# A change to a kernel

A Trainium2 kernel in raw Bass. Each change is traced through the code before it is run; then its result is given, and at the end why.

## The inputs

From the reference program:

~~~python
kernel_name = 'mk_gps_d2_gnn_r32_1842f0'
~~~

The reference program's inputs, by name, type and shape:

~~~text
x: float32 [625, 1024]
src: int32 [10625]
dst: int32 [10625]
edge_weight: float32 [10625]
L0_gnn_W: float32 [1024, 1024]
L0_mix_gamma1: float32 [1024]
L0_mix_beta1: float32 [1024]
L0_mix_wq: float32 [1024, 16, 64]
L0_mix_wk: float32 [1024, 16, 64]
L0_mix_wv: float32 [1024, 16, 64]
L0_mix_wo: float32 [16, 64, 1024]
L0_mix_w1: float32 [1024, 128]
L0_mix_b1: float32 [128]
L0_mix_w2: float32 [128, 1024]
L0_mix_b2: float32 [1024]
L0_ffn_gate_w: float32 [1024, 8]
L0_ffn_gate_up_w: float32 [8, 1024, 128]
L0_ffn_down_w: float32 [8, 64, 1024]
L1_gnn_rms_w: float32 [1024]
L1_gnn_W_down: float32 [1024, 256]
L1_gnn_Wl: float32 [256, 256]
L1_gnn_Wr: float32 [256, 256]
L1_gnn_att: float32 [4, 64]
L1_gnn_W_up: float32 [256, 1024]
L1_mix_Wq: float32 [1024, 1024]
L1_mix_Wk: float32 [1024, 1024]
L1_mix_Wv: float32 [1024, 1024]
L1_mix_Wo: float32 [1024, 1024]
L1_mix_bo: float32 [1024]
L1_mix_proj: float32 [266, 64]
L1_ffn_gate_w: float32 [16, 1024]
L1_ffn_We1: float32 [16, 511, 1024]
L1_ffn_be1: float32 [16, 511]
L1_ffn_We3: float32 [16, 511, 1024]
L1_ffn_be3: float32 [16, 511]
L1_ffn_We2: float32 [16, 1023, 512]
L1_ffn_be2: float32 [16, 1023]
L1_ffn_Ws1: float32 [1023, 1024]
L1_ffn_bs1: float32 [1023]
L1_ffn_Ws3: float32 [1023, 1024]
L1_ffn_bs3: float32 [1023]
L1_ffn_Ws2: float32 [1023, 1024]
L1_ffn_bs2: float32 [1023]
~~~

## The kernel

This version passes the check below. Parts that the changes do not touch are left out, as marked.

~~~python
from contextlib import ExitStack
import concourse.bass as bass
from concourse import mybir
F32 = mybir.dt.float32
BF16 = mybir.dt.bfloat16
F32R = mybir.dt.float32r
F16 = mybir.dt.float16
I32 = mybir.dt.int32
ACT = mybir.ActivationFunctionType
ALU = mybir.AluOpType
AX = mybir.AxisListType
P = 128
# ... lines 13 to 17 left out
HALF = 512
# ... lines 19 to 27 left out
BLK = 128
NBLK = (2 * N + NE1 * (BLK - 1)) // BLK
# ... lines 30 to 36 left out
    def mark(self, ins, by=1):
# ... lines 38 to 52 left out
class Ring:
    def __init__(self, banks, filled, emptied):
        self.banks, self.filled, self.emptied = banks, filled, emptied
        self.made = self.taken = 0
    def produce(self, pe):
        if self.made >= len(self.banks):
            pe.wait_ge(self.emptied, self.made - len(self.banks) + 1)
        self.made += 1
        return self.banks[(self.made - 1) % len(self.banks)]
    def consume(self, eng):
        self.taken += 1
        eng.wait_ge(self.filled, self.taken)
        return self.banks[(self.taken - 1) % len(self.banks)]
# ... lines 66 to 68 left out
class Weights:
# ... lines 70 to 85 left out
    def free(self, sem, value):
        self.freed.append((sem, value))
# ... lines 88 to 94 left out
def gps_kernel(nc, a, out):
    ctx = ExitStack()
    with ctx:
        def sem(name):
            return ctx.enter_context(nc.semaphore(name))
        def sb(name, shape, dt=F32, scope=ctx):
            return scope.enter_context(nc.sbuf_tensor(name, shape, dt))
# ... lines 102 to 113 left out
        token_d = dram("token_d", (AHEAD * BLK, 2), I32)
        routed_d = dram("routed_d", (2 * N + AHEAD * BLK, D))
# ... lines 116 to 126 left out
        banks = [ctx.enter_context(nc.psum_tensor(f"bank{i}", [P, HALF], F32)) for i in range(8)]
        d_filled, d_emptied = sem("d_filled"), sem("d_emptied")
        s_filled, s_emptied = sem("s_filled"), sem("s_emptied")
        dring = Ring(banks[0:4], d_filled, d_emptied)
        sring = Ring(banks[4:8], s_filled, s_emptied)
# ... lines 132 to 182 left out
        def dve_add_to_res(v, beside=None):
            for n, (t, cols, bank) in enumerate(rows_tiles(v)):
# ... lines 185 to 200 left out
        def pe_keep_busy(pe, n):
            sring.wait_empty(pe)
            for _ in range(n):
                pe.matmul(banks[7][:, 0:P], ones[:], ones[:], start=True, stop=True)
        def pe_transposes(pe, src, chunks=K):
            for k in range(chunks):
# ... lines 207 to 210 left out
                ins.then_inc(ring.filled, 1)
            for g in range(chunks // 4):
# ... lines 213 to 217 left out
                ins.then_inc(ring.filled, 1)
# ... lines 219 to 235 left out
        def pe_gemm_rows(pe, act_t, halves=2, chunks=K, beside=None):
            for h in range(halves):
                w = wt.take(pe)
                for t in range(T):
# ... lines 240 to 244 left out
                    if t == T - 1:
                        wt.free(dring.filled, dring.made)
                    if beside:
                        beside(h * T + t)
        def pe_gemm_cols(pe, act_t, halves=2, chunks=K, ring=dring):
            for h in range(halves):
                w = wt.take(pe)
                for m in range(4):
                    for at, n in TOKEN_PIECES:
# ... lines 254 to 257 left out
                        ins.then_inc(ring.filled, 1)
                wt.free(ring.filled, ring.made)
        def pe_gemm_slot(pe, act_t, chunks):
# ... lines 261 to 269 left out
            wt.free(dring.filled, dring.made)
# ... lines 271 to 334 left out
        with nc.Block() as block:
# ... lines 336 to 475 left out
            def _(v):
# ... lines 477 to 486 left out
                for n, (t, cols, bank) in enumerate(rows_tiles(v)):
# ... lines 488 to 492 left out
                for n, (m, cols, bank) in enumerate(cols_tiles(v)):
# ... lines 494 to 527 left out
            def _(s):
                def load_rows(c):
                    for k, row in enumerate((pid_d, a["edge_w"])):
# ... lines 531 to 584 left out
        with nc.Block() as block:
            @block.tensor
            def _(pe):
# ... lines 588 to 616 left out
                wt.free(dring.filled, dring.made)
# ... lines 618 to 732 left out
        with nc.Block() as block:
# ... lines 734 to 779 left out
            def _(s):
# ... lines 781 to 785 left out
                for t in range(T):
                    silu_done.mark(s.activation(sg[:, t, :].rearrange("r (e c) -> r e c", c=FF0),
                                                gu[:, t, :].rearrange("r (e c) -> r e c", c=2 * FF0)[:, :, 0:FF0],
                                                ACT.Silu))
# ... lines 790 to 809 left out
        with nc.Block() as block:
            @block.tensor
            def _(pe):
# ... lines 813 to 835 left out
                wt.free(dring.filled, dring.made)
# ... lines 837 to 991 left out
        with nc.Block() as block:
# ... lines 993 to 1019 left out
            def _(pe):
# ... lines 1021 to 1052 left out
                for u in range(UNITS + Q_LAG + 3):
                    h, t, p0 = u // T, u % T, DH * (u // T % 2)
                    if u < UNITS:
                        if u >= 1:
                            pe.wait_ge(hsem["k_exp"], u)
                        pe.matmul(banks[0][0:R, 0:M], k1_t[p0:p0 + DH, h // 2, tok(t)], proj[p0:p0 + DH, :],
                                  start=True, stop=True).then_inc(hsem["k_prod"], 1)
                    q = u - Q_LAG
                    if 0 <= q < UNITS:
# ... lines 1062 to 1064 left out
                        pe.matmul(banks[1 + q % 2][0:R, 0:M], q1_t[p0:p0 + DH, h // 2, tok(t)], proj[p0:p0 + DH, :],
                                  start=True, stop=True).then_inc(hsem["q_prod"], 1)
                    k = u - 1
                    if 0 <= k < UNITS:
# ... lines 1069 to 1073 left out
                        for c, (m0, m) in enumerate(CH):
                            ins = pe.matmul(banks[4 + h % 2][0:m, c * WIDE:(c + 1) * WIDE], kf[:, k % 2, m0:m0 + m],
# ... lines 1076 to 1079 left out
                    if 0 <= q < UNITS:
# ... lines 1081 to 1087 left out
                        for c, (m0, m) in enumerate(CH):
                            ins = pe.matmul(banks[6 + h % 2][0:R, at:at + 2 * (DH + 1)], qf_t[0:m, q % 2, c, :],
# ... lines 1090 to 1093 left out
                    if 0 <= q < UNITS:
# ... lines 1095 to 1099 left out
                        for c in range(3):
                            ins = pe.transpose(banks[3][0:MC, c * R:(c + 1) * R], qf[:, q % 2, c * MC:(c + 1) * MC],
# ... lines 1102 to 1136 left out
            def _(v):
# ... lines 1138 to 1153 left out
                for n, (t, cols, bank) in enumerate(rows_tiles(v)):
# ... lines 1155 to 1192 left out
                for u in range(UNITS + Q_LAG + 4):
                    q = u - Q_LAG
                    if 0 <= q < UNITS:
                        h, t = q // T, q % T
                        v.wait_ge(hsem["q_prod"], q + 1)
                        dve_step.mark(v.tensor_reduce(q_top[:, q % 2, 0:1], banks[1 + q % 2][0:R, 0:M], AX.X, ALU.max))
# ... lines 1199 to 1202 left out
                    if 0 <= q < UNITS and q % T == T - 1:
                        h = q // T
                        v.wait_ge(hsem["q_used"], q + 1)
                        rows_o = banks[6 + h % 2][0:R, 0:T * (DH + 1)].rearrange("r (t d) -> r t d", d=DH + 1)
# ... lines 1207 to 1212 left out
                    if 0 <= k < UNITS and k % T == T - 1:
# ... lines 1214 to 1217 left out
                        for c, (m0, m) in enumerate(CH):
                            ins = v.tensor_copy(context[0:m, h % 2, c, 0:DH + 1],
                                                banks[4 + h % 2][0:m, c * WIDE:c * WIDE + DH + 1])
# ... lines 1221 to 1248 left out
                for n, (t, cols, bank) in enumerate(rows_tiles(v)):
# ... lines 1250 to 1263 left out
            def _(s):
# ... lines 1265 to 1268 left out
                for side, buf in enumerate((q1_t, k1_t)):
# ... lines 1270 to 1275 left out
                for u in range(UNITS + Q_LAG + 2):
                    if u < UNITS:
# ... lines 1278 to 1281 left out
                        s.activation(kf[:, u % 2, :], banks[0][0:R, 0:M], ACT.Exp, bias=neg_k[:, t, h:h + 1])\
                            .then_inc(hsem["k_exp"], 1)
                    q = u - Q_LAG - 2
                    if 0 <= q < UNITS:
# ... lines 1286 to 1288 left out
                        turned = banks[3][0:MC, 0:3 * R].rearrange("p (c r) -> p c r", r=R)
# ... lines 1290 to 1296 left out
                    if 0 <= q < UNITS:
# ... lines 1298 to 1302 left out
                        s.activation(qf[:, q % 2, 0:M], banks[1 + q % 2][0:R, 0:M], ACT.Exp, bias=q_top[:, q % 2, 1:2])\
# ... lines 1304 to 1376 left out
        earlier = sb("earlier", [P, P], scope=s12)
        before = sb("before", [R, T + 1, NE1], scope=s12)
# ... lines 1379 to 1401 left out
        with nc.Block() as block:
            @block.tensor
            def _(pe):
# ... lines 1405 to 1410 left out
                for m in range(4 * 2):
# ... lines 1412 to 1420 left out
                    if m % 4 == 3:
                        wt.free(sring.filled, sring.made)
# ... lines 1423 to 1440 left out
            def _(v):
# ... lines 1442 to 1459 left out
                for n in range(1, -(-N // BLK)):
                    step(v.scalar_tensor_tensor(out=blocks[:], in0=count[:], scalar=float(n * BLK), in1=blocks[:],
# ... lines 1462 to 1469 left out
                step(v.scalar_tensor_tensor(out=pos[:], in0=blocks[:].unsqueeze(1).to_broadcast([R, T, NE1]),
                                            scalar=float(BLK), in1=pos[:], op0=ALU.mult, op1=ALU.add))
                for n, (scale, shift) in enumerate(((-1.0, FAR), (1.0, 1.0))):
# ... lines 1473 to 1490 left out
                for n, (m, cols, bank) in enumerate(cols_tiles(v)):
# ... lines 1492 to 1505 left out
            def _(s):
# ... lines 1507 to 1509 left out
                for m in range(K):
                    for at, n in TOKEN_PIECES:
                        bank = sring.consume(s)
                        s.activation(hid_t[:, m, at:at + n], bank[:, 0:n], ACT.Silu, bias=bs13[:, 0, m:m + 1])\
# ... lines 1514 to 1520 left out
            def _(pool):
                pool_rank(pool, r1, NE1)
                pool_step.mark(pool.memset(earlier[:], 0.0))
                pool_step.mark(pool.memset(no_node[:, :, 0], 0))
                pool_step.mark(pool.memset(sq_sum[:], 0.0))
                after(pool, pool_step)
                ffn_consts.mark(pool.affine_select(out=earlier[:], in_=earlier[:], compare_op=ALU.is_ge, fill=1.0,
                                                   base=0, pattern=[[-1, P]], channel_multiplier=1))
                for n in range(2):
                    for place in range(2):
                        ffn_consts.mark(pool.iota(node_id[:, n, :, place], [[R, T]], base=n * place * N,
                                                  channel_multiplier=1))
                ffn_consts.mark(pool.iota(no_node[:, :, 1], [[1, AHEAD]], base=2 * N, channel_multiplier=AHEAD))
                ffn_consts.mark(pool.iota(blk_i[:], [[1, AHEAD]], base=0, channel_multiplier=0))
                after(pool, ffn_consts)
                pool.dma_start(token_d.rearrange("(p j) o -> p (j o)", p=BLK),
                               no_node[:].rearrange("p j o -> p (j o)")).then_inc(tokens_out, 16)
                pool.wait_ge(slots_made, 1)
                pool.wait_ge(tokens_out, 16)
                after(pool, ffn_consts)
                for n in range(2):
                    for t in range(T):
                        pool.indirect_dma_start(
                            out=token_d, out_offset=bass.IndirectOffsetOnAxis(ap=slot_i[:, n, t:t + 1], axis=0),
                            in_=node_id[:, n, t, :], in_offset=None).then_inc(tokens_out, 16)
                n = 0
                for m in range(K):
                    for at, cols in TOKEN_PIECES:
                        n += 1
                        pool.wait_ge(units_made, n)
                        pool_step.mark(pool.tensor_tensor(hid_sq[:, at:at + cols], hid_t[:, m, at:at + cols],
                                                          hid_t[:, m, at:at + cols], ALU.mult))
                        after(pool, pool_step)
                        pool.tensor_tensor(sq_sum[:, at:at + cols], sq_sum[:, at:at + cols],
                                           hid_sq[:, at:at + cols], ALU.add).then_inc(squares_made, 1)
                        pool.wait_ge(squares_made, n)
                pool.wait_ge(tokens_out, 16 * (2 * T + 1))
                pool.dma_start(node_of[:], token_d.rearrange("(j p) o -> p j o", p=BLK),
                               allow_slow_non_contiguous=True).then_inc(nodes_in, 16)
                pool.wait_ge(nodes_in, 16)
            @block.sync
            def _(sp):
                sp.dma_start(gate16[:], a["gate16"]).then_inc(ffn_in, 16)
                sp.dma_start(bs13[:, 0, :], a["L1_bs1"]).then_inc(ffn_in, 16)
                sp.dma_start(bs13[:, 1, :], a["L1_bs3"]).then_inc(ffn_in, 16)
                sp.dma_start(bs2_b[:], a["L1_bs2"].to_broadcast([R, D])).then_inc(ffn_in, 16)
                sp.wait_ge(normed.sem, normed.n)
                sp.dma_start(xn3_d.rearrange("(t p) d -> p t d", p=R), shared[:]).then_inc(xn3_out, 16)
                wt.issue(sp)
                sp.wait_ge(slots_made, 1)
                for j in range(2):
                    expert = sp.value_load(expert_i[0:1, j:j + 1], min_val=0, max_val=NE1 - 1)
                    for m in range(3):
                        sp.wait_ge(*wt.freed[len(wt.sources) - SLOTS_W + 3 * j + m])
                        load_expert(sp, expert, m, 3 * j + m)
        s12.close()
        s13 = scope()
        picked = sb("picked", [P, 2, D], scope=s13)
        picked_t = sb("picked_t", [P, 2, K, BLK], scope=s13)
        gate_t = sb("gate_t", [P, 2, 4, BLK], scope=s13)
        unit_t = sb("unit_t", [P, 2, 4, BLK], scope=s13)
        unit_sq = sb("unit_sq", [P, 4, BLK], scope=s13)
        row_sq = sb("row_sq", [P, BLK], scope=s13)
        unit_step = sem("unit_step")
        index_of = sb("index_of", [P, 2], I32, scope=s13)
        place_of = sb("place_of", [P, 2], I32, scope=s13)
        place_ready, gather_ready = sem("place_ready"), sem("gather_ready")
        unit_sum = sb("unit_sum", [1, 2, BLK], scope=s13)
        b13 = sb("b13", [P, 2, 8], scope=s13)
        b2_b = sb("b2_b", [P, 2, D], scope=s13)
        out_rows = sb("out_rows", [P, 2, D], scope=s13)
        squares = sb("squares", [R, D], scope=s13)
        products = sb("products", [R, D], scope=s13)
        small = sb("small", [R, 24, T], scope=s13)
        picks = wring[:].rearrange("p s c -> p (s c)")[0:R, 0:2 * T * D].rearrange("r (n t d) -> r n t d", n=2, t=T)
        picks_in = [sem(f"picks_in_{t}") for t in range(T)]
        squared_rows, rooted = Steps(sem("squared_rows")), Steps(sem("rooted"))
        to_root, tail = Steps(sem("to_root")), Steps(sem("tail"))
        scales_made, first_scaled, second_added = sem("scales_made"), sem("first_scaled"), sem("second_added")
        blocks_done, z_made, res_done, out_in = sem("blocks_done"), sem("z_made"), sem("res_done"), sem("out_in")
        S, TIMES, WT, DOT, E, ROOT, INV, A, Y0, C, TMP, HALVES = (
            slice(0, 3), slice(3, 6), slice(6, 8), slice(8, 10), 10, 11, 12, 13, 14, slice(15, 17), slice(17, 20),
            slice(20, 23))
        bank_g, bank_u, bank_ta, bank_tb, bank_time, bank_o0, bank_o1 = banks[0:7]
        picked_in = [sem("picked_in_0"), sem("picked_in_1")]
        biases_in = [sem("biases_in_0"), sem("biases_in_1")]
        index_copied = sem("index_copied")
        stored = [sem("stored_0"), sem("stored_1")]
        (ta_filled, tb_filled, picked_made, g_filled, u_filled, gates_made, hidden_made, hidden_squared,
# ... lines 1610 to 1615 stand in the diff
                pairs = eng.value_load(pairs_i[0:1, 0:1], min_val=1, max_val=PAIRS)
                body(0, 0, 0, True)
                body(1, 0, 1, True)
                with eng.Fori(1, PAIRS) as i:
                    with eng.If(pairs > i):
                        body(2 * i, i, 0, False)
                        body(2 * i + 1, i, 1, False)
                return pairs
            def load_biases(s, j, parity):
                expert = s.value_load(expert_i[0:1, bass.ds(j, 1)], min_val=0, max_val=NE1 - 1)
                s.dma_start(b13[:, parity, :], bias_rows[bass.ds(expert, 1), :, :]
                            .rearrange("e p c -> (e p) c")).then_inc(biases_in[parity], 16)
                s.dma_start(b2_b[:, parity, :], a["expert_b2"][bass.ds(expert, 1), :].to_broadcast([P, D]))\
                    .then_inc(biases_in[parity], 16)
            @block.tensor
            def _(pe):
                pe_wait_evacuated(pe)
                def transposes(s):
                    for bank, k0, filled in ((bank_ta, 0, ta_filled), (bank_tb, 4, tb_filled)):
                        for k in range(4):
                            ins = pe.transpose(bank[:, k * BLK:(k + 1) * BLK], picked[:, s, (k0 + k) * P:(k0 + k + 1) * P],
                                               ident[:])
                        ins.then_inc(filled, 1)
                def routed(j, i, s, first):
                    pe.wait_ge(picked_made, 2 * j + 2)
# ... lines 1641 to 1660 stand in the diff
                                .then_inc(sums_filled, 1)
                        if c == 0:
                            pe.wait_ge(units_timed, j + 1)
                        for h, bank in enumerate((bank_o0, bank_o1)):
                            ins = pe.matmul(bank[:], unit_t[:, s, c, :], w[:, c * D + h * HALF:c * D + (h + 1) * HALF],
                                            start=(c == 1), stop=(c == 0))
                            if c == 0:
                                ins.then_inc(o_filled, 1)
                pe.wait_ge(picked_in[0], 16)
                transposes(0)
                pair_loop(pe, routed)
                for t in range(T - 1):
                    pe.wait_ge(second_added, t + 1)
                    for h in range(2):
                        cols = slice(h * HALF, (h + 1) * HALF)
                        pe.matmul(banks[2 * t + h][0:R, :], ident[0:R, 0:R], picks[:, 0, t, cols],
                                  start=True, stop=False)
                        ins = pe.matmul(banks[2 * t + h][0:R, :], ident[0:R, 0:R], shared[:, t, cols],
                                        start=False, stop=True)
                    ins.then_inc(z_made, 1)
            @block.vector
            def _(v):
                def evac():
                    return bank_tb[:].rearrange("p (k n) -> p k n", n=BLK)
# ... lines 1685 to 1698 stand in the diff
                        v.wait_ge(sums_filled, j)
                    v.tensor_reduce(row_sq[:], unit_sq[:].rearrange("p c n -> p n c"), AX.X, ALU.add)\
                        .then_inc(hidden_squared, 1)
                    v.wait_ge(tb_filled, j + 2)
                    v.tensor_copy(picked_t[:, 1 - s, 4:8, :], evac()).then_inc(picked_made, 1)
                    v.wait_ge(sums_filled, j + 1)
                    v.tensor_scalar(unit_sum[:, s, :], bank_time[0:1, 0:BLK], 1.0, 1e-6, ALU.add, ALU.max)\
                        .then_inc(sums_clipped, 1)
                    if not first:
                        v.wait_ge(stored[s], 16 * i)
                    for h, bank in enumerate((bank_o0, bank_o1)):
                        v.wait_ge(o_filled, 2 * j + 1 + h)
                        cols = slice(h * HALF, (h + 1) * HALF)
                        v.tensor_tensor(out_rows[:, s, cols], bank[:], b2_b[:, s, cols], ALU.add).then_inc(o_made, 1)
                def step(ins):
                    tail.mark(ins)
                    after(v, tail)
                def root_of(dst, value, halves):
                    v.sem_inc(to_root.sem, 1)
                    to_root.n += 1
                    v.wait_ge(rooted.sem, to_root.n)
                    step(v.reciprocal(halves, dst))
                    step(v.scalar_tensor_tensor(out=halves, in0=value, scalar=0.5, in1=halves, op0=ALU.mult, op1=ALU.mult))
                    step(v.scalar_tensor_tensor(out=dst, in0=dst, scalar=0.5, in1=halves, op0=ALU.mult, op1=ALU.add))
                def inverse_norm(inner):
                    step(v.tensor_scalar(small[:, E, :], inner, 1e-6, None, ALU.max))
                    root_of(small[:, ROOT, :], small[:, E, :], small[:, HALVES.start, :])
                    step(v.reciprocal(small[:, INV, :], small[:, ROOT, :]))
                def tiny(out, in0, in1, op):
                    step(v.tensor_tensor(out, in0, in1, op))
                def fused(out, in0, scalar, in1, op0, op1):
                    step(v.scalar_tensor_tensor(out=out, in0=in0, scalar=scalar, in1=in1, op0=op0, op1=op1))
                pair_loop(v, routed)
                w = w_pick
                t1, t2, t3 = (small[:, TIMES.start + n, :] for n in range(3))
                tmp = [small[:, TMP.start + n, :] for n in range(3)]
                inv, y0 = small[:, INV, :], small[:, Y0, :]
                for t in range(T):
                    v.wait_ge(picks_in[t], 32)
                    tail.mark(v.tensor_tensor_reduce(products[:], picks[:, 0, t, :], picks[:, 1, t, :], 1.0, 0.0,
                                                     ALU.mult, ALU.add, small[:, DOT.start, t:t + 1]))
                    after(v, tail)
                v.wait_ge(squared_rows.sem, 3 * T)
                step(v.tensor_scalar(small[:, S, :], small[:, S, :], 1.0, 1e-6, ALU.add, ALU.max))
                root_of(small[:, TIMES, :], small[:, S, :], small[:, HALVES, :])
                tiny(small[:, WT, :], w[:], small[:, TIMES.start:TIMES.start + 2, :], ALU.mult)
                step(v.tensor_copy(shared[:, :, 0], t3))
                fused(tmp[0], t1, 2.0, w[:, 0, :], ALU.mult, ALU.add)
                tiny(tmp[0], tmp[0], w[:, 0, :], ALU.mult)
                step(v.tensor_scalar(tmp[0], tmp[0], 1.0, None, ALU.add))
                inverse_norm(tmp[0])
                tiny(small[:, A, :], w[:, 0, :], inv, ALU.mult)
                fused(y0, small[:, WT.start, :], 1.0, inv, ALU.add, ALU.mult)
                tiny(tmp[0], y0, t2, ALU.mult)
                tiny(tmp[1], small[:, A, :], small[:, DOT.start, :], ALU.mult)
                tiny(tmp[0], tmp[0], tmp[1], ALU.subtract)
                fused(tmp[0], tmp[0], 2.0, w[:, 1, :], ALU.mult, ALU.add)
                tiny(tmp[0], tmp[0], w[:, 1, :], ALU.mult)
                step(v.tensor_scalar(tmp[0], tmp[0], 1.0, None, ALU.add))
                inverse_norm(tmp[0])
                tiny(small[:, C.start, :], small[:, A, :], inv, ALU.mult)
                v.sem_inc(scales_made, 1)
                tiny(small[:, C.start + 1, :], w[:, 1, :], inv, ALU.mult)
                tiny(y0, y0, small[:, WT.start + 1, :], ALU.add)
                tiny(y0, y0, inv, ALU.mult)
                for t in range(T):
                    v.wait_ge(first_scaled, t + 1)
                    step(v.scalar_tensor_tensor(out=picks[:, 0, t, :], in0=picks[:, 1, t, :],
                                                scalar=small[:, C.start + 1, t:t + 1], in1=picks[:, 0, t, :],
                                                op0=ALU.mult, op1=ALU.add))
                    tail.mark(v.tensor_tensor_reduce(products[:, 1:], picks[:, 0, t, 1:], shared[:, t, 1:], 1.0, 0.0,
                                                     ALU.mult, ALU.add, small[:, DOT.start + 1, t:t + 1]))
                    step(v.tensor_copy(picks[:, 0, t, 0:1], y0[:, t:t + 1]))
                    v.sem_inc(second_added, 1)
                tail.mark(v.tensor_tensor(picks[:, 1, T - 1, :], picks[:, 0, T - 1, :], shared[:, T - 1, :], ALU.add))
                tiny(tmp[0], y0, t3, ALU.mult)
                tiny(tmp[0], tmp[0], small[:, DOT.start + 1, :], ALU.subtract)
                step(v.tensor_scalar(tmp[0], tmp[0], 2.0, 2.0, ALU.mult, ALU.add))
                inverse_norm(tmp[0])
                for t in range(T - 1):
                    v.wait_ge(z_made, t + 1)
                    for h in range(2):
                        cols = slice(h * HALF, (h + 1) * HALF)
                        ins = v.scalar_tensor_tensor(out=res[:, t, cols], in0=banks[2 * t + h][0:R, :],
                                                     scalar=inv[:, t:t + 1], in1=res[:, t, cols],
                                                     op0=ALU.mult, op1=ALU.add)
                    ins.then_inc(res_done, 1)
                v.scalar_tensor_tensor(out=res[:, T - 1, :], in0=picks[:, 1, T - 1, :], scalar=inv[:, T - 1:T],
                                       in1=res[:, T - 1, :], op0=ALU.mult, op1=ALU.add).then_inc(res_done, 1)
            @block.scalar
            def _(s):
                def evac():
                    return bank_ta[:].rearrange("p (k n) -> p k n", n=BLK)
                load_biases(s, 0, 0)
                load_biases(s, 1, 1)
                def square(row, n, t):
                    if squared_rows.n:
                        after(s, squared_rows)
                    squared_rows.mark(s.activation(squares[:], row, ACT.Square, accum_out=small[:, n, t:t + 1]))
                for t in range(T):
                    square(shared[:, t, :], 2, t)
                s.wait_ge(ta_filled, 1)
# ... lines 1801 to 1808 stand in the diff
                    s.wait_ge(ta_filled, j + 2)
                    s.activation(picked_t[:, 1 - p, 0:4, :], evac(), ACT.Copy).then_inc(picked_made, 1)
                    s.wait_ge(sums_clipped, j + 1)
                    s.activation(unit_t[0:1, p, 0, :], unit_sum[:, p, :], ACT.Sqrt).then_inc(units_timed, 1)
                    s.wait_ge(o_made, 2 * j + 2)
                    load_biases(s, j + 2, p)
                pair_loop(s, routed)
                for t in range(T):
                    s.wait_ge(picks_in[t], 32)
                    for n in range(2):
                        square(picks[:, n, t, :], n, t)
                s.wait_ge(to_root.sem, 1)
                rooted.mark(s.activation(small[:, TIMES, :], small[:, S, :], ACT.Sqrt))
                for n in range(2, 5):
                    if n == 4:
                        s.wait_ge(scales_made, 1)
                        for t in range(T):
                            s.activation(picks[:, 0, t, :], picks[:, 0, t, :], ACT.Copy,
                                         scale=small[:, C.start, t:t + 1]).then_inc(first_scaled, 1)
                    s.wait_ge(to_root.sem, n)
                    rooted.mark(s.activation(small[:, ROOT, :], small[:, E, :], ACT.Sqrt))
            @block.gpsimd
            def _(pool):
                def gather(j, s, index):
                    pool.indirect_dma_start(out=picked[:, s, :], out_offset=None, in_=xn3_d,
                                            in_offset=bass.IndirectOffsetOnAxis(ap=index, axis=0))\
                        .then_inc(picked_in[s], 16)
                def routed(j, i, s, first):
                    pool.wait_ge(ta_filled, j + 1)
                    pool.wait_ge(tb_filled, j + 1)
                    pool.wait_ge(nodes_in, 16)
                    pool.tensor_copy(index_of[:, s:s + 1], node_of[:, bass.ds(j + 2, 1), 0]).then_inc(index_copied, 1)
                    if not first:
                        pool.wait_ge(stored[s], 16 * i)
                    pool.tensor_copy(place_of[:, s:s + 1], node_of[:, bass.ds(j, 1), 1]).then_inc(index_copied, 1)
                    pool.wait_ge(index_copied, 2 * j + 2)
                    pool.sem_inc(gather_ready, 1)
                    gather(j + 2, s, index_of[:, s:s + 1])
                    pool.wait_ge(o_made, 2 * j + 2)
                    pool.sem_inc(place_ready, 1)
                    pool.indirect_dma_start(out=routed_d,
                                            out_offset=bass.IndirectOffsetOnAxis(ap=place_of[:, s:s + 1], axis=0),
                                            in_=out_rows[:, s, :], in_offset=None).then_inc(stored[s], 16)
                pool.wait_ge(xn3_out, 16)
                for j in range(2):
                    gather(j, j, node_of[:, j, 0:1])
                pairs = pair_loop(pool, routed)
                for p in range(2):
                    pool.wait_ge(stored[p], pairs * 16)
                    pool.wait_ge(biases_in[p], pairs * 32 + 32)
                    pool.wait_ge(picked_in[p], pairs * 16 + 16)
            @block.sync
            def _(sp):
                def routed(j, i, s, first):
# ... lines 1863 to 1869 stand in the diff
                pairs = pair_loop(sp, routed)
                for p in range(2):
                    sp.wait_ge(stored[p], pairs * 16)
                    sp.sem_inc(blocks_done, 1)
                sp.wait_ge(blocks_done, 2)
                by_token = routed_d[0:2 * N, :].rearrange("(n t p) d -> t p n d", n=2, t=T)
                for t in range(T):
                    for r0, n in ((0, 112), (112, R - 112)):
                        sp.dma_start(picks[r0:r0 + n, :, t, :], by_token[t, r0:r0 + n]).then_inc(picks_in[t], 16)
                for t in range(T):
                    sp.wait_ge(res_done, t + 1)
                    for r0, n in ((0, 112), (112, R - 112)):
                        sp.dma_start(out[t * R + r0:t * R + r0 + n, :], res[r0:r0 + n, t, :]).then_inc(out_in, 16)
                sp.wait_ge(out_in, 32 * T)
        s13.close()
def _slot_rows(w, chunks):
    k, n = w.shape
    return w.reshape(chunks, P, n // HALF, HALF).transpose(2, 1, 0, 3).reshape(n // HALF, P, chunks * HALF)
def _chunked(w):
    k, n = w.shape
    return w.reshape(k // P, P, n).transpose(1, 0, 2).reshape(P, -1)
def _columns(v):
    return v.reshape(-1, P).T
def arrays_of(x, src, dst, edge_weight, **w):
    import numpy as np
    w = {k: np.asarray(v) for k, v in w.items()}
    z = np.zeros
    f = np.float32
    r = {}
    r["x"] = np.asarray(x)
    r["src"] = np.asarray(src).reshape(R, EB)
    r["dst"] = np.asarray(dst).reshape(R, EB)
    r["src_rows"], r["dst_rows"] = r["src"].T, r["dst"].T
    r["edge_w"] = np.asarray(edge_weight).reshape(R, EB).T.reshape(1, EDGES)
    r["L0_W"] = _slot_rows(w["L0_gnn_W"], K)
    for n in ("wq", "wk", "wv", "wo"):
        r[f"L0_{n}"] = _slot_rows(w[f"L0_mix_{n}"].reshape(D, D), K)
    r["L0_mlp"] = np.concatenate([_chunked(w["L0_mix_w1"]), w["L0_mix_w2"]], 1)
    r["gb"] = np.stack([_columns(w["L0_mix_gamma1"]), _columns(w["L0_mix_beta1"]), _columns(w["L1_gnn_rms_w"])], 1)
    r["gate8"] = np.concatenate([_chunked(w["L0_ffn_gate_w"]), z((P, GATE_W - NE0), f)], 1)
    r["gate16"] = np.concatenate([_chunked(w["L1_ffn_gate_w"].T), z((P, GATE_W - NE1), f)], 1)
    r["proj"] = np.concatenate([w["L1_mix_proj"].T] * 2, 0)
    r["L0_b1"] = w["L0_mix_b1"].reshape(P, 1)
    r["L0_b2"] = w["L0_mix_b2"].reshape(1, D)
    r["L0_gate_up"] = _slot_rows(w["L0_ffn_gate_up_w"].transpose(1, 0, 2).reshape(D, D), K)
    r["L0_down"] = _chunked(w["L0_ffn_down_w"].reshape(NE0 * FF0, D))
    r["L1_gnn_in"] = np.concatenate([_chunked(w["L1_gnn_W_down"]), _chunked(w["L1_gnn_Wl"]), _chunked(w["L1_gnn_Wr"])], 1)
    r["att"] = w["L1_gnn_att"].reshape(1, HID)
    r["L1_W_up"] = _chunked(w["L1_gnn_W_up"])
    for n in ("Wq", "Wk", "Wv", "Wo"):
        r[f"L1_{n}"] = _slot_rows(w[f"L1_mix_{n}"], K)
    r["L1_bo"] = w["L1_mix_bo"].reshape(1, D)
    for n in ("Ws1", "Ws3"):
        r[f"L1_{n}"] = _slot_rows(np.concatenate([z((1, D), f), w[f"L1_ffn_{n}"]], 0).T, K)
        b = w[f"L1_ffn_b{n[1:]}"]
        r[f"L1_b{n[1:]}"] = _columns(np.concatenate([z(1, f), b]))
    r["L1_Ws2"] = _slot_rows(np.concatenate([z((1, D), f), w["L1_ffn_Ws2"]], 0).T, K)
    r["L1_bs2"] = np.concatenate([z(1, f), w["L1_ffn_bs2"]]).reshape(1, D)
    e1 = np.concatenate([z((NE1, 1, D), f), w["L1_ffn_We1"]], 1).transpose(0, 2, 1)
    e3 = np.concatenate([z((NE1, 1, D), f), w["L1_ffn_We3"]], 1).transpose(0, 2, 1)
    e2 = np.concatenate([z((NE1, 1, INTER), f), w["L1_ffn_We2"]], 1).transpose(0, 2, 1)
    slots = [e.reshape(NE1, -1, P, e.shape[2]).transpose(0, 2, 1, 3).reshape(NE1, P, 4096) for e in (e1, e3, e2)]
    r["experts"] = np.stack(slots, 1).reshape(NE1 * 3 * P, 4096)
    b1 = np.concatenate([z((NE1, 1), f), w["L1_ffn_be1"]], 1).reshape(NE1, 4, P).transpose(0, 2, 1)
    b3 = np.concatenate([z((NE1, 1), f), w["L1_ffn_be3"]], 1).reshape(NE1, 4, P).transpose(0, 2, 1)
    r["expert_b13"] = np.concatenate([b1, b3], 2).reshape(NE1 * P, 8)
    r["expert_b2"] = np.concatenate([z((NE1, 1), f), w["L1_ffn_be2"]], 1)
    return {k: np.ascontiguousarray(v) for k, v in r.items()}
def kernel(**inputs):
    import concourse.bacc as bacc
    from concourse.bass_utils import run_bass_kernel_spmd
    arrays = {f"in_{k}": v for k, v in arrays_of(**inputs).items()}
    nc = bacc.Bacc("TRN2", target_bir_lowering=False, num_devices=1)
    args = {k[3:]: nc.dram_tensor(k, v.shape, mybir.dt.from_np(v.dtype), kind="ExternalInput").ap()
            for k, v in arrays.items()}
    result = nc.dram_tensor("result", (N, D), F32, kind="ExternalOutput").ap()
    gps_kernel(nc, args, result)
    r = run_bass_kernel_spmd(nc, [arrays], core_ids=[0])
    return r.results[0]["result"]
~~~

## The check

Each version is built for the chip and then run in the instruction-level simulator with its race detector on. The run must end, and the outputs must be finite and agree with the reference within bounds. A version can fail by a data race, a semaphore race, a deadlock, NaN or inf, wrong values, a read of memory that it has not written, or a refusal by the build. The simulator fills memory that was never written with NaN and refuses most reads of bytes that still belong to an earlier tile.

## Change 1, to the kernel above

~~~diff
--- before.py
+++ after.py
@@ -1610,6 +1610,7 @@
          sums_filled, sums_clipped, units_timed, o_filled, o_made) = (sem("routed_" + n) for n in (
              "ta_filled", "tb_filled", "picked_made", "g_filled", "u_filled", "gates_made", "hidden_made",
              "hidden_squared", "sums_filled", "sums_clipped", "units_timed", "o_filled", "o_made"))
+        CHUNK_ORDER = (1, 2, 3, 0)
         bias_rows = a["expert_b13"].rearrange("(e p) c -> e p c", p=P)
         with nc.Block() as block:
             def pair_loop(eng, body):
@@ -1641,20 +1642,20 @@
                     for m, (bank, filled) in enumerate(((bank_g, g_filled), (bank_u, u_filled))):
                         pe.wait_ge(wt.loaded[3 * s + m], 16 * i + 16 * (SLOT_LOADS[3 * s + m] + 1))
                         w = wring[:, 3 * s + m, :]
-                        for c in range(4):
+                        for c in CHUNK_ORDER:
                             for k in range(K):
                                 ins = pe.matmul(bank[:, c * BLK:(c + 1) * BLK],
                                                 w[:, k * HALF + c * P:k * HALF + (c + 1) * P], picked_t[:, s, k, :],
                                                 start=(k == 0), stop=(k == K - 1))
-                        ins.then_inc(filled, 1)
+                            ins.then_inc(filled, 1)
                     pe.wait_ge(picked_in[1 - s], 16 * i + 16 * (s + 1))
                     transposes(1 - s)
                     pe.wait_ge(wt.loaded[3 * s + 2], 16 * i + 16 * (SLOT_LOADS[3 * s + 2] + 1))
                     w = wring[:, 3 * s + 2, :]
                     if not (first and s == 0):
                         pe.wait_ge(o_made, 2 * j)
-                    pe.wait_ge(hidden_made, j + 1)
-                    for c in (1, 2, 3, 0):
+                    for n, c in enumerate(CHUNK_ORDER):
+                        pe.wait_ge(hidden_made, 4 * j + n + 1)
                         if c == 3:
                             pe.wait_ge(hidden_squared, j + 1)
                             pe.matmul(bank_time[0:1, 0:BLK], ones[:, 0:1], row_sq[:], start=True, stop=True)\
@@ -1685,14 +1686,13 @@
                 v.wait_ge(tb_filled, 1)
                 v.tensor_copy(picked_t[:, 0, 4:8, :], evac()).then_inc(picked_made, 1)
                 def routed(j, i, s, first):
-                    v.wait_ge(u_filled, j + 1)
                     v.wait_ge(gates_made, j + 1)
-                    for c in range(4):
-                        ins = v.scalar_tensor_tensor(out=unit_t[:, s, c, :], in0=bank_u[:, c * BLK:(c + 1) * BLK],
-                                                     scalar=b13[:, s, 4 + c:5 + c], in1=gate_t[:, s, c, :],
-                                                     op0=ALU.add, op1=ALU.mult)
-                    ins.then_inc(hidden_made, 1)
-                    v.wait_ge(hidden_made, j + 1)
+                    for n, c in enumerate(CHUNK_ORDER):
+                        v.wait_ge(u_filled, 4 * j + n + 1)
+                        v.scalar_tensor_tensor(out=unit_t[:, s, c, :], in0=bank_u[:, c * BLK:(c + 1) * BLK],
+                                               scalar=b13[:, s, 4 + c:5 + c], in1=gate_t[:, s, c, :],
+                                               op0=ALU.add, op1=ALU.mult).then_inc(hidden_made, 1)
+                    v.wait_ge(hidden_made, 4 * j + 4)
                     v.tensor_tensor(unit_sq[:], unit_t[:, s, :, :], unit_t[:, s, :, :], ALU.mult).then_inc(unit_step, 1)
                     v.wait_ge(unit_step, j + 1)
                     if not (first and s == 0):
@@ -1801,8 +1801,8 @@
                 s.activation(picked_t[:, 0, 0:4, :], evac(), ACT.Copy).then_inc(picked_made, 1)
                 def routed(j, i, p, first):
                     s.wait_ge(biases_in[p], 32 * i + 32)
-                    s.wait_ge(g_filled, j + 1)
-                    for c in range(4):
+                    for n, c in enumerate(CHUNK_ORDER):
+                        s.wait_ge(g_filled, 4 * j + n + 1)
                         ins = s.activation(gate_t[:, p, c, :], bank_g[:, c * BLK:(c + 1) * BLK], ACT.Silu,
                                            bias=b13[:, p, c:c + 1])
                     ins.then_inc(gates_made, 1)
@@ -1863,7 +1863,7 @@
                     if first:
                         return
                     expert = sp.value_load(expert_i[0:1, bass.ds(j, 1)], min_val=0, max_val=NE1 - 1)
-                    for m, (used, value) in enumerate(((g_filled, j - 1), (u_filled, j - 1), (o_filled, 2 * j - 2))):
+                    for m, (used, value) in enumerate(((g_filled, 4 * j - 4), (u_filled, 4 * j - 4), (o_filled, 2 * j - 2))):
                         sp.wait_ge(used, value)
                         sp.wait_ge(slots_made, 1)
                         load_expert(sp, expert, m, 3 * s + m)
~~~

### Trace

1. The diff, hunk by hunk.
- Hunk 1 adds `CHUNK_ORDER = (1, 2, 3, 0)`.
- Hunk 2, TensorE: the gate and up matmuls go through chunks in that order, and `then_inc(filled, 1)` moves inside the `c` loop, so `g_filled` and `u_filled` rise by 4 per block. The wait on `hidden_made` becomes per chunk, `4 * j + n + 1`. It touches `bank_g`, `bank_u`, `unit_t`.
- Hunk 3, VectorE: it waits on `u_filled` per chunk, reads `bank_u`, and increments `hidden_made` per chunk; the later wait becomes `4 * j + 4`.
- Hunk 4, ScalarE: it waits on `g_filled` per chunk before each Silu out of `bank_g`; `gates_made` still rises once per block.
- Hunk 5, SP: the waits on `g_filled` and `u_filled` become `4 * j - 4`.

2. Layout. Each bank is `[P, HALF]` fp32, 512 × 4 = 2048 bytes per partition, one whole PSUM bank. With `BLK = 128`, chunk c is columns 128c to 128c+127, all 128 partitions. So all four chunks of `bank_g` (`banks[0]`) lie in one bank and cover all four quadrants; the same holds for `bank_u` (`banks[1]`).

3. Do the counts add up? At j = 0, `g_filled` reaches 1, 2, 3, 4 after chunks 1, 2, 3, 0, and ScalarE waits for 1, 2, 3, 4 in the same chunk order. At j = 1 the values are 5 to 8, at j = 5 they are 21 to 24, and at the last block J they end at 4J+4. `u_filled` and `hidden_made` follow the same numbers on both sides. Each has a single producing engine, and the increment sits on the matmul with `k == K - 1`. The Trainium skill, page "TensorE: Matmul & The Clock Gate", states that matmuls start and end in program order, so a count of 4j+n+1 does mean that chunk is written. Every wait is reachable.

4. SP's waits. At j = 2, s = 0, SP waits for `g_filled >= 4`, which is the last gate matmul of block 0, the previous reader of slot 0. At j = 3 it waits for 8, the end of block 1, reader of slot 3. In general 4j−4 = 4(j−2)+4 ends block j−2. The same holds for `u_filled`. The weight slots are overwritten only after their readers finish. `wt.free` uses the ring semaphores, not these.

5. Does a `start=True` on a later chunk spoil an earlier one? It clears the written-bits over the whole bank, not the data. Each chunk's group runs k = 0 to K−1 before the next chunk begins, so no group is open when the bits clear. In `bank_o0` and `bank_o1`, `start=(c == 1)` is on the first chunk of the order and `stop=(c == 0)` on the last. Accumulation is intact.

6. ScalarE against TensorE in `bank_g`, j = 0. ScalarE passes `s.wait_ge(biases_in[p], 32 * i + 32)` with 32, then `s.wait_ge(g_filled, 4 * j + n + 1)` with 1, and reads columns 128 to 255. TensorE, after incrementing `g_filled` to 1, goes straight to the K matmuls of chunk 2, columns 256 to 383, then chunk 3, then chunk 0. Is there any wait between them? The quoted loop `for c in CHUNK_ORDER: for k in range(K): ins = pe.matmul(...)` holds none; TensorE's next wait is on `wt.loaded` for m = 1, after all four chunks. On ScalarE's side the read of chunk 1 needs only count 1. So the Silu read of chunk 1 has no order against the twelve-plus later writes of chunks 2, 3 and 0 (3K matmuls) into the same bank and the same quadrants. The removed `s.wait_ge(g_filled, j + 1)` stood for all four chunks and was what kept the two engines apart. The Trainium skill, page "PSUM — Partial Sum Buffer", states that two engines on one bank and quadrant at once collide even at disjoint columns, and that PSUM is to be guarded by bank and quadrant, not by address. The reads at counts 2 and 3 are likewise unordered against the remaining chunks; only the read of chunk 0 at count 4 follows all writes. This is a PSUM bank conflict that no semaphore orders, present in every block from j = 0.

7. VectorE against TensorE in `bank_u`. VectorE first waits `gates_made >= j + 1`, which follows the fourth Silu and hence all of `bank_g`'s matmuls, but says nothing of `bank_u`. It then needs `u_filled >= 4j + 1` and reads columns 128 to 255, while TensorE may still be writing chunks 2, 3 and 0 of that bank. The removed `v.wait_ge(u_filled, j + 1)` covered the whole bank. This is a second conflict of the same kind, later in the block.

8. Rewriting the banks in block j+1. TensorE waits `hidden_made >= 4j + 4` at n = 3 before its last output matmuls of block j. That count follows VectorE's last read of `bank_u`, which follows `gates_made >= j + 1` and so ScalarE's reads of `bank_g`. Block j+1's gate matmuls come after it. Closed by that wait.

9. `unit_t` reads by TensorE. For chunk c at position n, TensorE waits `hidden_made >= 4j + n + 1`, the increment on the write of that very chunk, since both engines use `CHUNK_ORDER`. This is SBUF, and the chunks are disjoint bytes. For c = 0, ScalarE's Sqrt writes `unit_t[0:1, p, 0, :]` after `sums_clipped`, which follows VectorE's wait for `4 * j + 4` and its square; TensorE reads it after `units_timed >= j + 1`. VectorE's writes of slot s in block j+2 follow `u_filled` of that block, behind block j's output matmuls in TensorE's order.

10. Is there a cycle at `c == 3`? TensorE waits `hidden_made >= 4j + 3`, then `hidden_squared >= j + 1`. VectorE reaches that increment after `hidden_made >= 4j + 4`, which needs `u_filled >= 4j + 4`, already issued by TensorE, and `sums_filled >= j` from the previous block. Nothing waits on a later TensorE instruction, so no deadlock arises. No buffer, shape or operand type is new.

11. Weighing. The counts, the weight slots, the accumulation flags and `unit_t` all close. The missing order in steps 6 and 7 follows from the printed lines and does not depend on the schedule: the reads sit at columns disjoint from the pending writes, but in the same bank and quadrants. The first met is ScalarE's read of `bank_g` chunk 1 at `g_filled` = 1 in block 0; the `bank_u` pair comes next. The check counts a PSUM bank conflict as a data race, and that is the expected failure.

Verdict before the run: it fails with a data race (chance of passing: 10 in 100).

### Result

The version failed with a data race.

~~~text
PsumBankConflict: PSUM bank conflict (core 0): Activation READ(bank0) and the earlier PE WRITE(bank0) both use PSUM bank 0, partitions 0-31, and nothing orders them: the earlier instruction is PE instruction #3453 and engine Activation is only synchronized with PE instructions through #3444.
Prior Instruction I-10119 :  PE Matmult out=[dt.float32@bank0_set+384:[[512, 128], [1, 128]]] in=[dt.float32@picked_t_set:[[2048, 128], [1, 128]], dt.float32@wring_set+384:[[24576, 128], [1, 128]]] start_tensor_calc=True stop_tensor_calc=False tile_size=(128, 128) tile_position=(0, 0) 
Current Instruction I-10914 : ACT Activation wait:S[routed_g_filled]>=1 out=[dt.float32@gate_t_set+128:[[1024, 128], [1, 128]]] in=[dt.float32@bank0_set+128:[[512, 128], [1, 128]], dt.float32@b13_set+1:[[16, 128], [1, 1]], 1, 0] func=ActivationFunctionType.Silu 
~~~

## Trying a fix

Step 6 found this: Activation's Silu, `routed_g_filled>=1`, reads bank0+128. PE #3444 ends chunk 1; #3453, nine later, opens chunk 3 at +384 after chunk 2's eight. Both readers must wait for count `4 * j + 4`; step 7's `u_filled` wait is the same slip.

~~~diff
--- before.py
+++ after.py
@@ -1688,6 +1688,6 @@
                 def routed(j, i, s, first):
                     v.wait_ge(gates_made, j + 1)
-                    for n, c in enumerate(CHUNK_ORDER):
-                        v.wait_ge(u_filled, 4 * j + n + 1)
+                    v.wait_ge(u_filled, 4 * j + 4)
+                    for c in CHUNK_ORDER:
                         v.scalar_tensor_tensor(out=unit_t[:, s, c, :], in0=bank_u[:, c * BLK:(c + 1) * BLK],
                                                scalar=b13[:, s, 4 + c:5 + c], in1=gate_t[:, s, c, :],
@@ -1802,6 +1802,6 @@
                 def routed(j, i, p, first):
                     s.wait_ge(biases_in[p], 32 * i + 32)
-                    for n, c in enumerate(CHUNK_ORDER):
-                        s.wait_ge(g_filled, 4 * j + n + 1)
+                    s.wait_ge(g_filled, 4 * j + 4)
+                    for c in CHUNK_ORDER:
                         ins = s.activation(gate_t[:, p, c, :], bank_g[:, c * BLK:(c + 1) * BLK], ACT.Silu,
                                            bias=b13[:, p, c:c + 1])
~~~

Count `4 * j + 4` follows the last matmul into `bank_g` or `bank_u`, and TensorE rewrites them only after `hidden_made` reaches `4 * j + 4`. Both waits are reachable, since TensorE fills both banks before it waits on `hidden_made`. The chunk order and the per-chunk handoff through `unit_t` stay. No tile or semaphore is added. The remaining risk is a race in that handoff which the first fault hid, but steps 8 to 10 hold. Chance of passing: 91 in 100.

The patched version passed the check.

The pass confirms that the two whole-bank waits cure the fault, though neither was tested alone and the version was not run on a chip. The patch gives up the overlap of reading a bank while it fills; `CHUNK_ORDER` and the per-chunk `hidden_made` stay. "Both readers must wait for count `4 * j + 4`" holds only while all four chunks share one bank and its quadrants. The #3444 reading takes K as 8, inferred from `picked_t[:, 0, 4:8, :]`.

## Why change 1 failed

The deciding rule comes from the Trainium skill, page "PSUM — Partial Sum Buffer": two engines must be kept apart per bank and quadrant, even at disjoint columns. Before the change, `g_filled` and `u_filled` rose once per block, after the last matmul into the bank, and the readers waited for `j + 1`.

A chip would be harmed when the accesses overlap (not run): that page reports `PSUM_COLLISION`, status 1004, and wrong data for colliding reads.

The trace in hindsight. Step 6 decided it, and its pair is the one reported. Step 3's remark that the increment sits on the matmul with `k == K - 1` holds for `g_filled` and `u_filled` but not for `hidden_made`, which rises on VectorE's `scalar_tensor_tensor`. The `bank_u` conflict of step 7 follows from the code but was not reported, since the run stopped earlier; the patched version closes it with `v.wait_ge(u_filled, 4 * j + 4)`. Steps 8 to 10 bear on the per-chunk `hidden_made`, which the patched version keeps, and its pass agrees with them.

To carry over. When a semaphore on matmul output is split from one increment per PSUM bank into one per column chunk, check whether the reader can start while TensorE still writes other columns of the same bank and quadrants. If the writes are to go on while an earlier piece is read out of PSUM, the pieces must lie in different banks or quadrants; within one bank and quadrant a semaphore must hold the writes back during the read.
